# A change to a kernel

A Trainium2 kernel in raw Bass. Each change is traced through the code before it is run; then its result is given, and at the end why.

## The inputs

From the reference program:

~~~python
kernel_name = 'mk_seq_postln_d2_jaxref_r4_0a384d'
~~~

The reference program's inputs, by name, type and shape:

~~~text
L0_attn_x: float32 [4, 2048, 256]
L0_attn_qkv_w: float32 [768, 256]
L0_attn_out_w: float32 [256, 256]
L0_attn_hex_w: float32 [6, 256]
L0_attn_hamming_lambda_logit: float32 []
L0_attn_q6_w: float32 [6, 256]
L0_attn_transforms: float32 [7, 6, 6]
L0_attn_transform_weights: float32 [16, 7]
L0_attn_scale_logit: float32 []
L0_attn_sips_alpha: float32 [1]
L0_attn_sips_beta: float32 [1]
L0_ffn_kernel: float32 [256, 256]
L0_ffn_bias: float32 [256]
L0_ffn_a: float32 [256, 16]
L0_ffn_b: float32 [16, 256]
L1_attn_Wq: float32 [256, 256]
L1_attn_Wk: float32 [256, 256]
L1_attn_Wv: float32 [256, 256]
L1_attn_Wo: float32 [256, 256]
L1_ffn_W_r: float32 [256, 256]
L1_ffn_W_k: float32 [256, 256]
L1_ffn_W_v: float32 [256, 256]
L1_ffn_mu_r: float32 [256]
L1_ffn_mu_k: float32 [256]
~~~

## The kernel

This version passes the check below. Parts that the changes do not touch are left out, as marked.

~~~python
from contextlib import ExitStack
import concourse.bass as bass
from concourse import mybir
F32 = mybir.dt.float32
BF16 = mybir.dt.bfloat16
I32 = mybir.dt.int32
ACT = mybir.ActivationFunctionType
ALU = mybir.AluOpType
AX = mybir.AxisListType
B, T, D = 4, 2048, 256
H, HD = 16, 16
P = 128
DC = D // P
TG = 512
GB = T // TG
TT = TG // P
# ... lines 17 to 19 left out
NHQ = H // HQ
NF = 12
VW = 32
NS = 6
NPART = 3
QROWS = NS * HD
FROWS = NS * NF
MASKED = -1.0e30
# ... lines 28 to 31 left out
def wait(eng, sem, value, passed, apart=False):
    eng.wait_ge(sem, value)
    if apart or eng.engine in APART:
        eng.sem_inc(passed, 1)
class Count:
    CREDIT = 8
    def __init__(self, sem, passed, unit=1):
        self.sem, self.passed, self.unit = sem, passed, unit
    def start(self, eng):
        eng.sem_inc(self.sem, self.CREDIT * self.unit)
    def done(self, ins):
        ins.then_inc(self.sem, self.unit)
    def wait(self, eng, item, apart=False):
        wait(eng, self.sem, (item + (1 + self.CREDIT)) * self.unit, self.passed, apart)
class Stores:
    def __init__(self, sems, passed, n=1):
        self.sems, self.passed, self.unit = sems, passed, 16 * n
    def start(self, eng):
        for sem in self.sems:
            eng.sem_inc(sem, self.unit)
    def done(self, ins, slot):
        ins.then_inc(self.sems[slot], 16)
    def wait(self, eng, slot, use):
        wait(eng, self.sems[slot], (use + 2) * self.unit, self.passed)
# ... lines 56 to 64 left out
class Phase:
# ... lines 66 to 71 left out
    def sem(self, name):
        self.sems.append(self.nc.alloc_semaphore(f"{self.name}_{name}"))
# ... lines 74 to 77 left out
    def count(self, name, unit=1):
        return Count(self.sem(name), self.passed, unit)
    def stores(self, name, slots, n=1):
        return Stores([self.sem(f"{name}{i}") for i in range(slots)], self.passed, n)
def setup_phase(nc, kn, ins):
    with ExitStack() as ctx:
        ph = Phase(nc, ctx, "setup")
        loaded, done, exps, pe_done, pool_done = (ph.sem(n) for n in ("loaded", "done", "exps", "pe_done", "pool_done"))
        tw = ph.sb("tw", [NF, H, 7])
        tr = ph.sb("tr", [NF, 6, 7])
        mx = ph.sb("mx", [NF, H])
        sm = ph.sb("sm", [NF, H])
        prod = ph.sb("prod", [NF, H, 6, 7])
        mh = ph.sb("mh", [NF, H, 6])
        mag = ph.sb("mag", [NF, H, NF])
        rowabs = ph.sb("rowabs", [NF, H])
# ... lines 94 to 103 left out
        def _(sp):
# ... lines 105 to 113 left out
            for part in range(3):
                for half in range(B * H // 32):
# ... lines 116 to 130 left out
        def _(pe):
            pe.wait_ge(exps, 4)
            pe.matmul(kn["ps"][:, 0, 0:H], kn["ones"][0:NF, :], rowabs[:], start=True, stop=True).then_inc(pe_done, 1)
        @block.vector
        def _(dve):
# ... lines 136 to 138 left out
            ch.link(dve, dve.tensor_reduce(mx[:], tw[:], AX.X, ALU.max))
            dve.tensor_tensor(tw[:], tw[:], mx[:].unsqueeze(2).to_broadcast([NF, H, 7]), ALU.subtract).then_inc(exps, 1)
# ... lines 141 to 151 left out
            ch.link(dve, dve.tensor_reduce(sm[:], tw[:], AX.X, ALU.add))
            ch.link(dve, dve.reciprocal(sm[:], sm[:]))
            ch.link(dve, dve.tensor_tensor(tw[:], tw[:], sm[:].unsqueeze(2).to_broadcast([NF, H, 7]), ALU.mult))
            for h in range(H):
                ch.link(dve, dve.tensor_tensor(prod[:, h], tr[:], tw[:, h:h + 1, :].to_broadcast([NF, 6, 7]), ALU.mult))
            ch.link(dve, dve.tensor_reduce(mh[:], prod[:], AX.X, ALU.add))
            for h in range(H):
                ch.link(dve, dve.tensor_scalar(kn["C"][:, h, 0:6], kn["ident"][0:NF, 0:6], sc[0:NF, 6:7], None, ALU.mult))
            ch.link(dve, dve.tensor_scalar(kn["C"][:, :, 6:12], mh[:], sc[0:NF, 7:8], None, ALU.mult))
# ... lines 161 to 163 left out
            dve.tensor_reduce(rowabs[:], mag[:], AX.X, ALU.add).then_inc(exps, 1)
            dve.wait_ge(pe_done, 1)
            ch.link(dve, dve.tensor_reduce(bnd[:, 0:1], kn["ps"][:, 0, 0:H], AX.X, ALU.max))
# ... lines 167 to 184 left out
def project_phase(nc, kn, layer, w, x_d, NB=B):
    rope = layer == 1
    tiles = ([] if rope else [("g", 0)]) + [("q", 0), ("q", 1), ("k", 0), ("k", 1)] + ([] if rope else [("f", 0), ("f", 1)])
    NTL = len(tiles)
    NTB = GB * NTL
    N, NG = NB * NTB, NB * GB
    R = 4
    RP = 8 if rope else NTL
    rows_of = {"q": P, "k": P, "f": 96, "g": NF}
    V_AT = (NTL // 2 - 1, NTL - 1)
# ... lines 195 to 197 left out
    with ExitStack() as ctx:
# ... lines 199 to 211 left out
        wq_s, wk_s, wv_s = (ph.sb(n, [P, DC, D]) for n in ("wq", "wk", "wv"))
# ... lines 213 to 216 left out
        vs = ph.sb("vs", [P, 2, TT, H, VW])
# ... lines 218 to 224 left out
        else:
            w12_s, f12 = ph.sb("w12", [P, DC, NF]), ph.sb("f12", [NF, 2, TG])
        n_w = 16 * (5 if rope else 4)
        ps = kn["ps"]
        block = ctx.enter_context(nc.Block())
        def tile_of(J):
            G, j = divmod(J, NTL)
            kind, m = tiles[j]
# ... lines 233 to 244 left out
        def _(sp):
            for gq in range(GB):
                load_x(sp, 0, gq)
                if gq == 0:
                    for name, t in [("wq", wq_s), ("wk", wk_s), ("wv", wv_s)]:
# ... lines 250 to 253 left out
                    else:
                        sp.dma_start(w12_s[:], w["w12"]).then_inc(w_in, 16)
            v_out.start(sp)
            for J in range(N):
                G, b, gq, j, kind, m, n, r, rp = tile_of(J)
                low.wait(sp, J)
                if rope:
                    for q in range(NHQ):
                        row = G * D + q * (HQ * HD) + m * VW
                        sp.dma_start(kn[f"{kind}_d"][:, row:row + VW, :].rearrange("k r t -> r k t"),
                                     parts[q * VW:(q + 1) * VW, rp]).then_inc(parts_out[rp], 16)
                else:
                    per = {"g": NF, "f": H * NF}.get(kind, D)
# ... lines 267 to 269 left out
                if j == NTL - 1:
                    v_sb.wait(sp, G * 2 + 1)
                    for q in range(NHQ):
                        v_out.done(sp.dma_start(
                            kn["v_d"][b * NHQ + q, :, gq * TT:(gq + 1) * TT, :],
                            vs[:, gq % 2, :, q * HQ:(q + 1) * HQ, :].rearrange("p t h n -> p t (h n)")), gq % 2)
# ... lines 276 to 281 left out
            for J in range(N - RP, N):
# ... lines 283 to 286 left out
        def _(pool):
            for c in (low, rot):
                c.start(pool)
            for s in range(N + L_LOW):
                if rope and s < N:
# ... lines 292 to 302 left out
        def _(act):
            for c in (xt_sb, hi, v_sb, feat, sq):
                c.start(act)
            def v_half(G, half):
# ... lines 307 to 309 left out
                v_sb.done(act.activation(vs[:, G % 2, 2 * half:2 * half + 2, :, 0:HD],
                                         ps[:, VB].rearrange("p (t h d) -> p t h d", t=2, h=H), ACT.Copy))
# ... lines 312 to 316 left out
            def others(G, j):
                if j in V_AT:
                    v_half(G, V_AT.index(j))
# ... lines 320 to 324 left out
            for s in range(N + L_HI):
                if rope and 1 <= s <= N:
                    others(*divmod(s - 1, NTL))
                if s >= L_HI:
# ... lines 329 to 336 left out
                    elif kind == "g":
                        prj.wait(act, J)
                        feat.done(act.activation(f12[:, G % 2], ps[0:NF, PRJ0 + r], ACT.Tanh))
# ... lines 340 to 347 left out
        def _(pe):
# ... lines 349 to 351 left out
            def transposes(G):
                b, gq = divmod(G, GB)
# ... lines 354 to 361 left out
            for s in range(N + L_NORM):
                if s < N:
# ... lines 364 to 368 left out
                    elif j == 0:
# ... lines 370 to 377 left out
                    else:
                        for c in range(DC):
                            lhs = w12_s[:, c, :] if kind == "g" else (wq_s if kind == "q" else wk_s)[:, c, m * P:(m + 1) * P]
                            mm = pe.matmul(ps[0:n, PRJ0 + r], lhs, xt[:, u, c], start=c == 0, stop=c == DC - 1)
                    prj.done(mm)
                    if j in V_AT:
                        half = V_AT.index(j)
                        v_sb.wait(pe, G * 2 + half - 1)
                        for t in range(2 * half, 2 * half + 2):
                            for c in range(DC):
                                mm = pe.matmul(ps[:, VB, (t % 2) * D:(t % 2 + 1) * D], xt[:, u, c, t * P:(t + 1) * P], wv_s[:, c, :], start=c == 0, stop=c == DC - 1)
# ... lines 389 to 399 left out
        def _(dve):
            for c in (rest, mid, mul, nmax):
                c.start(dve)
            dve.memset(vs[:], 1.0).then_inc(ones_set, 1)
            if rope:
                dve.wait_ge(w_in, n_w)
            for s in range(N + max(L_MID, L_NORM + 1)):
                if rope and s < N and s % 2 == 1:
                    G, b, gq, *_ = tile_of(s)
                    cols = slice(gq * TG, (gq + 1) * TG)
                    prj.wait(dve, s)
                    for J in (s - 1, s):
# ... lines 412 to 415 left out
                        dve.tensor_tensor(qcos[:, r], ps[:, PRJ0 + r], cos_s[:, cols], ALU.mult)
                        mul.done(dve.tensor_tensor(qsin[:, r], ps[:, PRJ0 + other], sin_s[:, cols], ALU.mult))
                if L_REST <= s < N + L_REST:
# ... lines 419 to 424 left out
                if L_MID <= s < N + L_MID:
# ... lines 426 to 429 left out
                if rope and s > L_NORM and s % 2 == 0:
# ... lines 431 to 433 left out
                    nmax.done(dve.tensor_reduce(nrm[:, 0 if kind == "q" else 1, G:G + 1], ps[:, NORM], AX.X, ALU.max))
            if rope:
                nmax.wait(dve, N // 2 - 1)
                dve.tensor_reduce(top[:, 0:2], nrm[:], AX.X, ALU.max).then_inc(fold, 1)
# ... lines 438 to 443 left out
def load_stacks(eng, kn, layer, b, quad, c, st, sem, by_head=False):
    n = 0
    def load(stack, name, per, first, shared=False):
        nonlocal n
        wide = HQ * per
        at = b * (GB * per) + c * per if shared else b * (GB * NHQ * wide) + c * (NHQ * wide) + quad * wide
        for part in range(NPART):
# ... lines 451 to 453 left out
            src = src[:, bass.ds(at, per if shared else wide), :]
            for h in range(HQ if by_head and not shared else 1):
                if shared:
                    rows, dst = src.rearrange("s r t -> r s t"), into
                elif by_head:
# ... lines 459 to 461 left out
                if first:
                    rows = rows.to_broadcast([per, n_s, rows.shape[-1]])
                eng.dma_start(dst, rows).then_inc(sem, 16)
                n += 1
    load(st["k"], "k_d", HD, False)
    load(st["q"], "q_d", HD, True)
    if layer == 0:
        load(st["g"], "g_d", NF, False, shared=True)
        load(st["f"], "f_d", NF, True)
    return n
def even_steps():
    steps = []
    for g in range(GB):
        d = g * CB
        for kb in range(d):
            steps.append(([(g, kb, 0, 0, TG)], []))
            if kb == 0 and g % 2 == 1:
                steps.append(([(g - 1, d - 2, 2 * P, 0, 2 * P), (g, d + 2, 2 * P, 2 * P, 2 * P)], [0, 2 * P]))
        steps.append(([(g, d, 0, 0, TG)], [0]))
        steps.append(([(g, d + 3, 3 * P, 0, P), (g, d + 1, P, P, 3 * P)], [0, P]))
    return steps
def attend_phase(nc, kn, layer, w=None):
    steps = even_steps()
    NST = len(steps)
    ends = [[g for g in range(GB) if max(i for i, (ps_, _) in enumerate(steps) if any(p[0] == g for p in ps_)) == s] for s in range(NST)]
    kept_at = [sum(1 for _, m in steps[:s] if m) for s in range(NST)]
    N_SET = B * NHQ
    N = N_SET * NST
    NG = N_SET * GB
    ND = sum(1 for _, m in steps if m)
    R = 4
# ... lines 493 to 522 stand in the diff
        ones_in = ph.sem("ones_in")
        stacks_in = [ph.sem(f"stacks_in{u}") for u in range(QU)]
        qk = ph.count("qk")
        th = ph.count("th")
        ex = ph.count("ex")
        sc = ph.count("sc")
        pr = ph.count("pr")
        kept = ph.count("kept")
        pv = ph.count("pv")
        o_tr, o_rc, o_mul, o_n = (ph.count(n) for n in ("o_tr", "o_rc", "o_mul", "o_n"))
        padded = ph.sem("padded")
        o_out = ph.stores("o_out", 2, HQ)
        q_s = ph.sb("q", [SR, QU, HQ, TG], BF16)
        k_s = ph.sb("k", [SR, KU, HQ, TG], BF16)
        v_s = ph.sb("v", [P, KU, CB, HQ * VW])
        if layer == 0:
            f_s = ph.sb("f", [FR, QU, HQ, TG], BF16)
            g_s = ph.sb("g", [FR, KU, TG], BF16)
            tanh_s = ph.sb("tanh", [P, 2, HQ, TG])
        prob = ph.sb("prob", [P, R, HQ, TG])
        NTB = TG // VW
        ot_s, oq_s = (ph.sb(n, [P, 2, NTB, VW]) for n in ("ot", "oq"))
        rc_s = ph.sb("rc", [P, 2, NTB])
        on_s = ph.sb("on", [P, 2, TG])
        if layer == 0:
            w_in, x_in, ones_set = ph.sem("w_in"), [ph.sem(f"x_in{u}") for u in range(2)], ph.sem("ones_set")
            bg_ps, bg_ev = ph.count("bg_ps"), ph.count("bg_ev")
            hi, rest, mid, low = (ph.count(n) for n in ("hi", "rest", "mid", "low"))
            parts_out, v_out = ph.stores("parts_out", 2), ph.stores("v_out", 2, NHQ)
            wq_s, wk_s, wv_s = (ph.sb(n, [P, DC, D]) for n in ("wq", "wk", "wv"))
            w12_s = ph.sb("w12", [P, DC, NF])
            xt_s = ph.sb("xt", [P, 2, DC, TG])
            f12 = ph.sb("f12", [NF, 2, TG])
            raw = ph.sb("raw", [P, 2, TG])
            rem = ph.sb("rem", [P, TG])
            parts = ph.sb("parts", [P, 2, 3, TG], BF16)
            vs = ph.sb("vs", [P, 2, 2, H, VW])
        ps = kn["ps"]
        N_LOAD = NPART * (4 if layer == 0 else 2) + 2
        block = ctx.enter_context(nc.Block())
        def at(S):
            it, s = divmod(S, NST)
            return (it, s) + steps[s]
        def blocks(t, masked):
            first, step = masked[0], masked[1] - masked[0] if len(masked) > 1 else P
            return t[..., first:first + step * len(masked)].rearrange("... (m n) -> ... m n", n=step)[..., 0:P]
        @block.sync
        def _(sp):
            def load(n):
                it, c = divmod(n, GB)
                qu, ku, sem = n % QU, n % KU, stacks_in[n % QU]
                st = {"q": q_s[:, qu], "k": k_s[:, ku]}
                if layer == 0:
                    st.update(f=f_s[:, qu], g=g_s[:, ku])
                done = load_stacks(sp, kn, layer, it // NHQ, it % NHQ, c, st, sem)
                shift = st["f"][FROWS:FROWS + 3] if layer == 0 else st["q"][QROWS:QROWS + 3]
                sp.dma_start(shift, kn["shift_d"][:, it * HQ:(it + 1) * HQ, c * TG:(c + 1) * TG]).then_inc(sem, 16)
                sp.dma_start(v_s[:, ku], kn["v_d"][it, :, c * CB:(c + 1) * CB, :]).then_inc(sem, 16)
                assert done + 2 == N_LOAD
            def load_x(X):
# ... lines 583 to 590 stand in the diff
                        at_kb = gq * CB + 2 * m
                        v_out.done(sp.dma_start(kn["v_d"][b * NHQ + q, :, at_kb:at_kb + 2, :],
                                                vs[:, m, :, q * HQ:(q + 1) * HQ, :].rearrange("p t h n -> p t (h n)")), m)
                    if m == 1 and X + 2 < NX:
                        load_x(X + 2)
                else:
                    low.wait(sp, tile)
                    per = {"g": NF, "f": H * NF}.get(kind, D)
                    row = b * (GB * per) + gq * per + m * n
                    parts_out.done(sp.dma_start(kn[f"{kind}_d"][:, row:row + n, :].rearrange("k r t -> r k t"), parts[0:n, tile % 2]), tile % 2)
            def projected(X):
                for tile in (X * NTL + NTL - 2, X * NTL + NTL - 1):
                    parts_out.wait(sp, tile % 2, tile // 2)
                for m in range(2):
                    v_out.wait(sp, m, X)
            def store_o(n):
                it, g = divmod(n, GB)
                o_n.wait(sp, n)
                for h in range(HQ):
                    row = it * HQ * HD + h * HD
                    o_out.done(sp.dma_start(kn["o_d"][row:row + HD, g * TG:(g + 1) * TG], on_s[VW * h:VW * h + HD, n % 2]), n % 2)
            o_out.start(sp)
            if layer == 0:
                parts_out.start(sp)
                v_out.start(sp)
                sp.dma_start(g_s[FROWS:FROWS + 3], kn["ones_d"][:, 0:KU * TG].rearrange("p (u t) -> p u t", u=KU)).then_inc(ones_in, 16)
            else:
                sp.dma_start(k_s[QROWS:QROWS + 3], kn["ones_d"][:, 0:KU * HQ * TG].rearrange("p (u h t) -> p u h t", u=KU, h=HQ)).then_inc(ones_in, 16)
            for n in range(QU):
                load(n)
                if layer == 0 and n == 0:
                    for name, t in (("wq", wq_s), ("wk", wk_s), ("wv", wv_s), ("w12", w12_s)):
# ... lines 623 to 629 stand in the diff
                        n = it * GB + g
                        if n + QU < NG:
                            o_tr.wait(sp, n)
                            b = (n + QU) // (GB * NHQ)
                            if layer == 0 and b > 0 and (n + QU) // GB % NHQ == 0:
                                projected((b - 1) * GB + (n + QU) % GB)
# ... lines 636 to 643 stand in the diff
                o_out.wait(sp, u, NG // 2 - 1)
        @block.tensor
        def _(pe):
# ... lines 647 to 654 stand in the diff
                    if kind == "g":
                        pe.wait_ge(x_in[X % 2], 16 * (X // 2 + 1))
# ... lines 657 to 680 stand in the diff
                    n = it * GB + pieces[0][0]
                    pe.wait_ge(stacks_in[n % QU], (n // QU + 1) * (16 * N_LOAD))
                if layer == 1:
                    pr.wait(pe, 2 * S + pair - 3)
                elif pair == 0:
                    th.wait(pe, S - 1)
                for h in (2 * pair, 2 * pair + 1):
                    bank = QK0 + (h if layer == 0 else 2 * ((2 * S + pair) % 3) + h % 2)
                    for g, kb, q0, col, w in pieces:
                        n, c = it * GB + g, it * GB + kb // CB
                        keys = k_s[:, c % KU, h, (kb % CB) * P:(kb % CB + 1) * P]
                        mm = pe.matmul(ps[:, bank, col:col + w], keys, q_s[:, n % QU, h, q0:q0 + w], start=True, stop=True)
                if layer == 1 or pair == 1:
                    qk.done(mm)
            def extra(S, h):
                it, _, pieces, masked = at(S)
                sc.wait(pe, S * HQ + h - 2)
                for g, kb, q0, col, w in pieces:
                    n, c = it * GB + g, it * GB + kb // CB
                    mm = pe.matmul(ps[:, E0 + h % 2, col:col + w], g_s[:, c % KU, (kb % CB) * P:(kb % CB + 1) * P], f_s[:, n % QU, h, q0:q0 + w], start=True, stop=not masked)
                    if masked:
                        mm = pe.matmul(ps[:, E0 + h % 2, col:col + P], kn["identb"][:], kn["mask_kq"][:], start=False, stop=True)
                ex.done(mm)
            def weigh(S):
                it, s, pieces, masked = at(S)
                if layer == 0:
                    pr.wait(pe, S)
                elif masked:
                    kept.wait(pe, (it * ND + kept_at[s]) * 2 + 1)
                else:
                    pr.wait(pe, S * 2 + 1)
                for g, kb, q0, col, w in pieces:
                    n, c = it * GB + g, it * GB + kb // CB
                    if kb == 0:
                        o_tr.wait(pe, n - 2)
                        X = it - 1 if g == 0 else it
                        if g in ahead and 0 <= X < NX:
                            bg_ev.wait(pe, X * NU + ahead[g])
                    for h in range(HQ):
                        mm = pe.matmul(ps[VW * h:VW * (h + 1), O0 + n % 2, q0:q0 + w], v_s[:, c % KU, kb % CB, h * VW:(h + 1) * VW], prob[:, S % R, h, col:col + w], start=kb == 0, stop=g in ends[s] and (g, kb) == [p[:2] for p in pieces if p[0] == g][-1])
                pv.done(mm)
            scores(0, 0)
            scores(0, 1)
            for S in range(N + LAG):
                if layer == 1 and S + 1 < N:
                    scores(S + 1, 0)
                if S >= LAG:
                    weigh(S - LAG)
# ... lines 729 to 749 stand in the diff
                        low.wait(act, tile - 2 * NTL)
                    bg_ev.done(act.activation(f12[:, X % 2], ps[0:NF, bank], ACT.Tanh))
            for S in range(N + 1):
                if S < N:
                    if layer == 0:
                        qk.wait(act, S)
                        sc.wait(act, (S - 2) * HQ + HQ - 1)
                        th.done(act.activation(tanh_s[:, S % 2], ps[:, QK0:QK0 + HQ], ACT.Tanh, scale=kn["rbeta"][:, 0:1]))
                    else:
                        for pair in range(2):
                            qk.wait(act, S * 2 + pair)
                            bank = QK0 + 2 * ((2 * S + pair) % 3)
                            pv.wait(act, S - R)
                            pr.done(act.activation(prob[:, S % R, 2 * pair:2 * pair + 2], ps[:, bank:bank + 2], ACT.Exp, scale=float(HD) ** -0.5))
                if S > 0 and unit_at(S - 1) is not None:
                    feature(unit_at(S - 1))
                if S > 0 and layer == 0:
                    sc.wait(act, (S - 1) * HQ + HQ - 1)
                    pr.done(act.activation(prob[:, (S - 1) % R], prob[:, (S - 1) % R], ACT.Exp))
        @block.vector
        def _(dve):
            for c in (sc, o_tr, o_rc, o_mul, o_n, kept) + ((bg_ev,) if layer == 0 else ()):
                c.start(dve)
            dve.memset(oq_s[:], 0.0).then_inc(padded, 1)
            dve.wait_ge(padded, 1)
            if layer == 0:
# ... lines 776 to 790 stand in the diff
                    if part == 0:
                        pv.wait(dve, S)
                        o_mul.wait(dve, G - 2)
                        o_tr.done(dve.transpose(ot_s[:, v].rearrange("p b n -> p (b n)"), ps[:, O0 + v]))
                    elif part == 1:
                        o_tr.wait(dve, G)
                        o_rc.done(dve.reciprocal(rc_s[:, v], ot_s[:, v, :, HD]))
                    elif part == 2:
                        o_rc.wait(dve, G)
                        o_n.wait(dve, G - 2)
                        o_mul.done(dve.tensor_tensor(oq_s[:, v, :, 0:HD], ot_s[:, v, :, 0:HD], rc_s[:, v].unsqueeze(2).to_broadcast([P, NTB, HD]), ALU.mult))
                    else:
                        o_mul.wait(dve, G)
                        o_out.wait(dve, v, G // 2 - 1)
                        o_n.done(dve.transpose(on_s[:, v], oq_s[:, v].rearrange("p b n -> p (b n)")))
                del due[:count]
            def diagonal(S):
                masked = at(S)[3]
                for pair in range(2):
                    pr.wait(dve, S * 2 + pair)
                    block = blocks(prob[:, S % R, 2 * pair:2 * pair + 2], masked)
# ... lines 812 to 821 stand in the diff
                    sc.done(dve.scalar_tensor_tensor(prob[:, S % R, h], tanh_s[:, S % 2, h], kn["alpha"][:, 0:1],
                                                     ps[:, E0 + h % 2], ALU.mult, ALU.add))
            due = []
            for S in range(N + LAG + 1):
                if S > LAG:
                    it, s, *_ = at(S - LAG - 1)
                    due += [(S - LAG - 1, it * GB + g, part) for g in ends[s] for part in range(4)]
                if S < N and layer == 0:
                    sums(S, due)
                else:
                    if S < N and at(S)[3]:
                        diagonal(S)
                    normalise(due, len(due))
            assert not due
        if layer == 0:
            @block.gpsimd
            def _(pool):
# ... lines 839 to 846 stand in the diff
                    bg_ev.wait(pool, j)
                    parts_out.wait(pool, u, tile // 2 - 1)
                    hi.done(pool.tensor_copy(parts[0:n, u, 0], src))
                    hi.wait(pool, tile)
                    low.wait(pool, tile - 1)
                    rest.done(pool.tensor_tensor(rem[0:n], src, parts[0:n, u, 0], ALU.subtract))
                    rest.wait(pool, tile)
                    mid.done(pool.tensor_copy(parts[0:n, u, 1], rem[0:n]))
                    mid.wait(pool, tile)
                    low.done(pool.tensor_tensor(parts[0:n, u, 2], rem[0:n], parts[0:n, u, 1], ALU.subtract))
def row_max_phase(nc, kn, layer, w=None):
    SR, FR = QROWS, FROWS
    with ExitStack() as ctx:
        ph = Phase(nc, ctx, f"max{layer}")
        stacks_in, qk, th, sc, mx, nm, tp, out = (ph.sem(n) for n in ("stacks_in", "qk", "th", "sc", "mx", "nm", "tp", "out"))
        st = {"q": ph.sb("q", [SR, HQ, T], BF16), "k": ph.sb("k", [SR, HQ, T], BF16)}
        if layer == 0:
            st["f"], st["g"] = ph.sb("f", [FR, HQ, T], BF16), ph.sb("g", [FR, T], BF16)
        tanh_s = ph.sb("tanh", [P, TG])
        score = ph.sb("score", [P, TG])
        cmax = ph.sb("cmax", [P, GB])
        nmax = ph.sb("nmax", [P, HQ * KB])
        parts = ph.sb("parts", [HQ * KB, 3, P], BF16)
        rem = ph.sb("rem", [HQ * KB, P])
        flag = ph.sb("flag", [P, 1], I32)
        flagged = ph.sem("flagged")
        tiles = [("g", 0), ("q", 0), ("q", 1), ("k", 0), ("k", 1), ("f", 0), ("f", 1)] if layer == 0 else []
        NTL = len(tiles)
        NTB = GB * NTL
        rows_of = {"q": P, "k": P, "f": 96, "g": NF}
        if layer == 0:
            w_in, x_in, tile_ps, feat, split, tile_out = (ph.sem(n) for n in ("w_in", "x_in", "tile_ps", "feat", "split", "tile_out"))
            wq_s, wk_s = (ph.sb(n, [P, DC, D]) for n in ("wq", "wk"))
            w12_s, f12 = ph.sb("w12", [P, DC, NF]), ph.sb("f12", [NF, TG])
            xt_s = ph.sb("xt", [P, DC, TG])
            tparts = ph.sb("tparts", [P, 3, TG], BF16)
            trem = ph.sb("trem", [P, TG])
        ps = kn["ps"]
# ... lines 885 to 895 left out
        def _(sp):
            wide = sp.value_load(flag[0:1, 0:1], min_val=0, max_val=1)
            with sp.If(wide == 1):
                if layer == 0:
                    for name, t in (("wq", wq_s), ("wk", wk_s), ("w12", w12_s)):
                        sp.dma_start(t[:], w[name]).then_inc(w_in, 16)
                    with sp.Fori(0, B - 1) as b:
                        for gq in range(GB):
                            J0 = b * NTB + gq * NTL
                            wait(sp, split, J0 * 4 + 1, ph.passed)
                            sp.dma_start(xt_s[:], w["xt"][:, :, bass.ds((b + 1) * T + gq * TG, TG)]).then_inc(x_in, 16)
                            for t, (kind, m) in enumerate(tiles):
                                n, per = rows_of[kind], {"g": NF, "f": H * NF}.get(kind, D)
                                row = (b + 1) * (GB * per) + gq * per + m * n
                                wait(sp, split, (J0 + t) * 4 + 5, ph.passed)
                                sp.dma_start(kn[f"{kind}_d"][:, bass.ds(row, n), :].rearrange("k r t -> r k t"), tparts[0:n]).then_inc(tile_out, 16)
                    wait(sp, tile_out, (B - 1) * NTB * 16 + 16, ph.passed)
                with sp.Fori(0, B) as b:
                    with sp.Fori(0, NHQ) as quad:
                        it = b * NHQ + quad
                        wait(sp, nm, it + 1, ph.passed)
                        for c in range(GB):
                            cols = slice(c * TG, (c + 1) * TG)
                            load_stacks(sp, kn, layer, b, quad, c, {n: t[:, :, cols] if n != "g" else t[:, cols] for n, t in st.items()}, stacks_in, by_head=True)
# ... lines 920 to 924 left out
        def _(pe):
            wide = pe.value_load(flag[0:1, 0:1], min_val=0, max_val=1)
            with pe.If(wide == 1):
                if layer == 0:
                    pe.wait_ge(w_in, 48)
                    with pe.Fori(0, B - 1) as b:
                        for gq in range(GB):
                            pe.wait_ge(x_in, (b * GB + gq + 1) * 16)
                            for t, (kind, m) in enumerate(tiles):
                                n, J = rows_of[kind], b * NTB + gq * NTL + t
                                pe.wait_ge(split, J * 4 + 1)
                                if kind == "f":
                                    mm = pe.matmul(ps[0:n, 3], kn["Cq"][:].rearrange("p q e h -> p (q e h)")[:, m * n:(m + 1) * n], f12[:], start=True, stop=True)
                                else:
                                    for c in range(DC):
                                        lhs = w12_s[:, c, :] if kind == "g" else (wq_s if kind == "q" else wk_s)[:, c, m * P:(m + 1) * P]
                                        mm = pe.matmul(ps[0:n, 3], lhs, xt_s[:, c], start=c == 0, stop=c == DC - 1)
                                mm.then_inc(tile_ps, 1)
                with pe.Fori(0, B * NHQ) as it:
                    pe.wait_ge(stacks_in, (it + 1) * (16 * N_LOAD))
                    for n, (h, qb, c, w) in enumerate(chunks):
# ... lines 946 to 961 left out
        def _(act):
            wide = act.value_load(flag[0:1, 0:1], min_val=0, max_val=1)
            with act.If(wide == 1):
                if layer == 0:
                    with act.Fori(0, B - 1) as b:
                        for gq in range(GB):
                            act.wait_ge(tile_ps, b * NTB + gq * NTL + 1)
                            act.activation(f12[:], ps[0:NF, 3], ACT.Tanh).then_inc(feat, 1)
                    with act.Fori(0, B * NHQ) as it:
                        for n, (h, qb, c, w) in enumerate(chunks):
# ... lines 972 to 977 left out
        def _(dve):
            wide = dve.value_load(flag[0:1, 0:1], min_val=0, max_val=1)
            with dve.If(wide == 1):
                if layer == 0:
                    dve.sem_inc(split, 1)
                    dve.sem_inc(tile_out, 16)
                    with dve.Fori(0, B - 1) as b:
                        for gq in range(GB):
                            for t, (kind, m) in enumerate(tiles):
                                n, J = rows_of[kind], b * NTB + gq * NTL + t
# ... lines 988 to 992 left out
                                dve.tensor_copy(tparts[0:n, 0], src).then_inc(split, 1)
                                dve.wait_ge(split, J * 4 + 2)
                                dve.tensor_tensor(trem[0:n], src, tparts[0:n, 0], ALU.subtract).then_inc(split, 1)
                                dve.wait_ge(split, J * 4 + 3)
                                dve.tensor_copy(tparts[0:n, 1], trem[0:n]).then_inc(split, 1)
                                dve.wait_ge(split, J * 4 + 4)
                                dve.tensor_tensor(tparts[0:n, 2], trem[0:n], tparts[0:n, 1], ALU.subtract).then_inc(split, 1)
                dve.sem_inc(mx, 1)
                dve.sem_inc(nm, 1)
                with dve.Fori(0, B * NHQ) as it:
                    n_row = 0
                    for n, (h, qb, c, w) in enumerate(chunks):
# ... lines 1005 to 1012 left out
                        dve.tensor_reduce(cmax[:, c:c + 1], src, AX.X, ALU.max).then_inc(mx, 1)
                        dve.wait_ge(mx, it * NCH + n + 2)
                        if c == qb // (TG // P):
                            row = h * KB + qb
                            dve.tensor_reduce(nmax[:, row:row + 1], cmax[:, 0:c + 1], AX.X, ALU.max).then_inc(sc, 1)
# ... lines 1018 to 1030 left out
class Norm:
    def __init__(self, ph, name, slots=2):
        self.slots = slots
        self.st = ph.sb(f"{name}_st", [P, slots, TT, 6])
        self.mv = ph.sb(f"{name}_mv", [P, slots, TT, 2])
        self.sd = ph.sb(f"{name}_sd", [P, slots, TT])
        self.rs = ph.sb(f"{name}_rs", [P, slots, TT])
        self.nb = ph.sb(f"{name}_nb", [P, slots, TT])
        self.stats, self.agg, self.root, self.inv, self.shift, self.out = (
            ph.count(f"{name}_{n}") for n in ("stats", "agg", "root", "inv", "shift", "out"))
    def start(self, dve=None, act=None):
        for eng, counts in ((dve, (self.stats, self.agg, self.inv, self.shift, self.out)), (act, (self.root,))):
            if eng is not None:
                for c in counts:
                    c.start(eng)
    def take(self, dve, g, u, rows, wait_row):
        self.out.wait(dve, g - self.slots)
# ... lines 1048 to 1051 left out
        self.stats.wait(dve, g, apart=True)
# ... lines 1053 to 1073 left out
def over_groups(eng, order, do):
    ahead = 3
    for at in range(B * GB + ahead):
        for step in order:
            g = at - int(step[0])
            if 0 <= g < B * GB:
                do(step[1:], g // GB, g % GB, g)
def middle_phase(nc, kn, w, x_d, out_d):
    NG, N = B * GB, 4 * B * GB
    QU, R, RP = 3, 4, 8
    Y, XT, PRJ, VB, NORM = 0, 2, 4, 6, 7
    with ExitStack() as ctx:
# ... lines 1086 to 1105 left out
        vs = ph.sb("vs", [P, 2, TT, H, VW])
        nrm, top = ph.sb("nrm", [P, 2, NG]), ph.sb("top", [P, 8])
        ps = kn["ps"]
# ... lines 1109 to 1113 left out
        def halves(t):
            return [slice(0, 2), slice(2, 4)][t]
# ... lines 1116 to 1119 left out
        def _(sp):
            def load(g):
                b, gq = divmod(g, GB)
                sp.dma_start(o_s[:, g % QU], kn["o_d"][b * D:(b + 1) * D, gq * TG:(gq + 1) * TG].rearrange("(c p) t -> p c t", p=P)).then_inc(o_in[g % QU], 16)
                sp.dma_start(xs[:, g % QU], rows(x_d, g)).then_inc(x_in[g % QU], 16)
            def store(J):
                g, (kind, m) = J // 4, (("q", 0), ("q", 1), ("k", 0), ("k", 1))[J % 4]
                low.wait(sp, J)
                for q in range(NHQ):
                    row = g * D + q * (HQ * HD) + m * VW
# ... lines 1130 to 1143 left out
            for i in range(NG + 3):
# ... lines 1145 to 1156 left out
                if has(i - 2):
                    g = i - 2
                    v_sb.wait(sp, g * 2 + 1)
                    for q in range(NHQ):
                        v_out.done(sp.dma_start(
                            kn["v_d"][g // GB * NHQ + q, :, g % GB * TT:(g % GB + 1) * TT, :],
                            vs[:, g % 2, :, q * HQ:(q + 1) * HQ, :].rearrange("p t h n -> p t (h n)")), g % 2)
            for J in range(N - RP, N):
# ... lines 1165 to 1169 left out
        def _(pe):
            for c in (y1, t1_ps, y2, t2_ps, prj, v_ps, norm):
                c.start(pe)
            def token_rows(bank, lhs, rhs, half):
                for t in range(2 * half, 2 * half + 2):
                    for c in range(DC):
                        mm = pe.matmul(ps[:, bank, (t % 2) * D:(t % 2 + 1) * D], lhs[:, c, t * P:(t + 1) * P], rhs[:, c, :], start=c == 0, stop=c == DC - 1)
# ... lines 1177 to 1184 left out
            def project(J):
                g, kind, m = J // 4, wq if J % 4 < 2 else wk, J % 2
                mul.wait(pe, J // 2 * 2 - 1)
                for c in range(DC):
                    mm = pe.matmul(ps[:, PRJ + m], kind[:, c, m * P:(m + 1) * P], xt2[:, g % 2, c], start=c == 0, stop=c == DC - 1)
                prj.done(mm)
# ... lines 1191 to 1201 left out
            for i in range(NG + 3):
                g = i - 2
                if has(g):
# ... lines 1205 to 1207 left out
                    project(4 * g)
                    project(4 * g + 1)
# ... lines 1210 to 1222 left out
                if has(g):
                    project(4 * g + 2)
# ... lines 1225 to 1230 left out
                if has(g):
                    project(4 * g + 3)
# ... lines 1233 to 1242 left out
        def _(act):
# ... lines 1244 to 1261 left out
            def values(g, half):
# ... lines 1263 to 1265 left out
                v_sb.done(act.activation(vs[:, g % 2, 2 * half:2 * half + 2, :, 0:HD],
                                         ps[:, VB].rearrange("p (t h d) -> p t h d", t=2, h=H), ACT.Copy))
# ... lines 1268 to 1310 left out
        def _(dve):
# ... lines 1312 to 1315 left out
            dve.memset(vs[:], 1.0).then_inc(ones_set, 1)
            def turn(J):
                g, r, m = J // 4, J % R, J % 2
                cols = slice(g % GB * TG, (g % GB + 1) * TG)
# ... lines 1320 to 1324 left out
                dve.tensor_tensor(qcos[:, r], ps[:, PRJ + m], cos_s[:, cols], ALU.mult)
                mul.done(dve.tensor_tensor(qsin[:, r], ps[:, PRJ + 1 - m], sin_s[:, cols], ALU.mult))
# ... lines 1327 to 1330 left out
            def largest(g, which):
                norm.wait(dve, g * 2 + which)
                nmax.done(dve.tensor_reduce(nrm[:, which, g:g + 1], ps[:, NORM], AX.X, ALU.max))
# ... lines 1334 to 1377 left out
            dve.tensor_reduce(top[:, 0:2], nrm[:], AX.X, ALU.max).then_inc(fold, 1)
# ... lines 1379 to 1416 left out
def post1_phase(nc, kn, w, x_d, out_d):
    NG, QU = B * GB, 4
    Y1, XT0, RB, KV = 0, 2, 4, 6
    with ExitStack() as ctx:
# ... lines 1421 to 1444 left out
        ps = kn["ps"]
# ... lines 1446 to 1450 left out
        def two(half):
            return slice(2 * half, 2 * half + 2)
        @block.sync
        def _(sp):
            def load(g):
                b, gq = divmod(g, GB)
# ... lines 1457 to 1476 left out
        def _(pe):
            for c in (y1, xt_ps, k_ps, r_ps, v_ps):
                c.start(pe)
            def token_rows(bank, lhs, rhs, half):
                for t in range(2 * half, 2 * half + 2):
                    for c in range(DC):
                        mm = pe.matmul(ps[:, bank, (t % 2) * D:(t % 2 + 1) * D], lhs[:, c, t * P:(t + 1) * P], rhs[:, c, :], start=c == 0, stop=c == DC - 1)
# ... lines 1484 to 1549 left out
        def _(dve):
# ... lines 1551 to 1556 left out
            def mixed(which, done, before, last, g):
                for c in range(DC):
                    xt_sb.wait(dve, g * DC + c)
                    before.wait(dve, g * DC + c)
                    last()
# ... lines 1562 to 1619 left out
def two_blocks(nc, a, out):
    with ExitStack() as ctx:
# ... lines 1622 to 1625 left out
        kn = {
            "ps": ctx.enter_context(nc.psum_tensor("ps", [P, 8, TG], F32)),
# ... lines 1628 to 1630 left out
            "C": sb("C", [NF, H, NF]), "Cq": sb("Cq", [NF, NHQ, NF, HQ]), "w4": sb("w4", [P, DC, D]),
            "alpha": sb("alpha", [P, 1]), "rbeta": sb("rbeta", [P, 1]), "wide": sb("wide", [P, 2]), "eps": sb("eps", [P, 1]),
            "q_d": dram("q_parts", [3, B * GB * D, TG], BF16), "k_d": dram("k_parts", [3, B * GB * D, TG], BF16),
            "f_d": dram("f_parts", [3, B * GB * H * NF, TG], BF16), "g_d": dram("g_parts", [3, B * GB * NF, TG], BF16),
            "v_d": dram("v_ones", [B * NHQ, P, KB, HQ * VW]), "shift_d": dram("shift", [3, B * H, T], BF16),
# ... lines 1636 to 1640 left out
        with nc.Block() as block:
            @block.sync
            def _(sp):
                for i, name in enumerate(("ident", "ones", "keep")):
                    sp.dma_start(kn[name][:], a["consts"][i]).then_inc(const_in, 16)
                for i, name in enumerate(("identb", "headsum", "mask_kq", "mask_qk")):
# ... lines 1647 to 1664 left out
def kernel(**inputs):
# ... lines 1666 to 1676 left out
    behind = _np.where(r[:, None] > r[None, :], MASKED, 0.0).astype(_np.float32)
    inv_freq = _np.float32(1.0) / _np.power(_np.float32(10000.0), _np.arange(0, HD, 2, dtype=_np.float32) / _np.float32(HD))
# ... lines 1679 to 1682 left out
    def halves(a):
        return a.reshape(NHQ, HQ, 2, HD // 2, D).transpose(2, 0, 3, 1, 4).reshape(D, D)
    def by_row(a):
        return a.reshape(NHQ, HQ, HD, D).transpose(0, 2, 1, 3).reshape(D, D)
# ... lines 1687 to 1689 left out
    arrays = {
        "consts": _np.stack([eye, _np.ones((P, P), _np.float32), keep]),
        "constsb": _np.stack([eye, headsum, behind, behind.T]).astype(_md.bfloat16),
# ... lines 1693 to 1699 left out
        "tw": spread(x["L0_attn_transform_weights"], NF),
# ... lines 1701 to 1714 left out
~~~

## The check

Each version is built for the chip and then run in the instruction-level simulator with its race detector on. The run must end, and the outputs must be finite and agree with the reference within bounds. A version can fail by a data race, a semaphore race, a deadlock, NaN or inf, wrong values, a read of memory that it has not written, or a refusal by the build. The simulator fills memory that was never written with NaN and refuses most reads of bytes that still belong to an earlier tile.

## Change 1, to the kernel above

~~~diff
--- before.py
+++ after.py
@@ -493,30 +493,30 @@
     LAG = 2
     QU, KU = 3, 6
     QK0, E0, O0 = 0, 4, 6
-    tiles = [("g", 0), ("q", 0), ("q", 1), ("k", 0), ("k", 1), ("f", 0), ("f", 1)]
+    tiles = [("g", 0), ("q", 0), ("k", 0), ("f", 0), ("f", 1), ("q", 1), ("k", 1)]
     NTL = len(tiles)
-    kinds = tiles + [("v", 0), ("v", 1)]
-    NU = len(kinds)
     NX = (B - 1) * GB if layer == 0 else 0
-    plan = ["9a 9b", "12a 12b 12b 13a", "13b 14a 14b 15a", "15b 16a 16b 19a", "24a 24b 24b 25a", "25b 26a", "26b 27a", "27b 28a 28b 29a", "29b 30a 30b 31a"]
-    slots = {}
-    for u, places in enumerate(plan):
-        places = places.split()
-        for i, p in enumerate(places):
-            slots.setdefault(p, []).append((u, i, i == len(places) - 1))
-    bank_of = {u: O0 + (1 if 1 <= u <= 3 else 0) for u in range(NU)}
-    behind = {0: 0, 1: 1, 4: 2}
-    ahead = {2: 0, 3: 3, 0: 8}
-    def pieces(S, place):
+    plan = [("g", 0, None, "9a 9b"), ("q", 0, 0, "12b 13a"), ("q", 0, 1, "13b 14a"), ("k", 0, 0, "14b 15a"), ("k", 0, 1, "15b 16a"),
+            ("f", 0, None, "16b 19a"), ("f", 1, None, "19b 20a"), ("q", 1, 0, "24b 25a"), ("q", 1, 1, "25b 26a"), ("k", 1, 0, "26b 27a"),
+            ("k", 1, 1, "27b 28a"), ("v", 0, 0, "28b 29a"), ("v", 0, 1, "29b 30a"), ("v", 1, 0, "30b 31a"), ("v", 1, 1, "31b 32a")]
+    NU = len(plan)
+    places = {p: (u, i) for u, (_, _, _, both) in enumerate(plan) for i, p in enumerate(both.split())}
+    behind = {0: 0, 1: 1, 7: 2}
+    ahead = {2: 0, 3: 6, 0: 14}
+    def piece_at(S, place):
         it, s = divmod(S, NST)
-        return [(it * NU + u, i, last) for u, i, last in slots.get(f"{s}{place}", [])] if 0 <= it < NX else []
+        if not 0 <= it < NX or f"{s}{place}" not in places:
+            return None
+        u, i = places[f"{s}{place}"]
+        return it * NU + u, i
     def unit_at(S):
-        ended = [j for j, i, last in pieces(S, "a") + pieces(S, "b") if last]
+        ended = [found[0] for found in (piece_at(S, "a"), piece_at(S, "b")) if found and found[1] == 1]
         return ended[0] if ended else None
     def unit(j):
         X, u = divmod(j, NU)
-        kind, m = kinds[u]
-        return X, kind, m, X * NTL + u, {"q": P, "k": P, "f": 96, "g": NF, "v": P}[kind], bank_of[u]
+        kind, m, half, _ = plan[u]
+        tile = X * NTL + tiles.index((kind, m)) if kind != "v" else None
+        return X, kind, m, half, tile, {"q": P, "k": P, "f": 96, "g": NF, "v": P}[kind], O0 + (1 if 1 <= u <= 6 else 0)
     SR, FR = (QROWS, FROWS + 3) if layer == 0 else (QROWS + 3, 0)
     with ExitStack() as ctx:
         ph = Phase(nc, ctx, f"att{layer}")
@@ -583,8 +583,10 @@
                 b, gq = X // GB + 1, X % GB
                 sp.dma_start(xt_s[:, X % 2], w["xt"][:, :, b * T + gq * TG:b * T + (gq + 1) * TG]).then_inc(x_in[X % 2], 16)
             def store_unit(j):
-                X, kind, m, tile, n, bank = unit(j)
+                X, kind, m, half, tile, n, bank = unit(j)
                 b, gq = X // GB + 1, X % GB
+                if half == 0:
+                    return
                 if kind == "v":
                     bg_ev.wait(sp, j)
                     for q in range(NHQ):
@@ -623,7 +625,8 @@
                         sp.dma_start(t[:], w[name]).then_inc(w_in, 16)
                     load_x(0)
                     load_x(1)
-            for S in range(N + 8):
+            BACK = 14 if layer == 0 else 7
+            for S in range(N + BACK):
                 if 4 <= S < N + 4:
                     it, s, *_ = at(S - 4)
                     for g in ends[s]:
@@ -636,8 +639,8 @@
                             load(n + QU)
                 if 5 <= S < N + 5 and unit_at(S - 5) is not None:
                     store_unit(unit_at(S - 5))
-                if 7 <= S < N + 7:
-                    it, s, *_ = at(S - 7)
+                if S >= BACK:
+                    it, s, *_ = at(S - BACK)
                     for g in ends[s]:
                         store_o(it * GB + g)
             for u in range(2):
@@ -647,8 +650,8 @@
             for c in (qk, ex, pv) + ((bg_ps,) if layer == 0 else ()):
                 c.start(pe)
             pe.wait_ge(ones_in, 16)
-            def project(j, i, done):
-                X, kind, m, tile, n, bank = unit(j)
+            def project(j, i):
+                X, kind, m, half, tile, n, bank = unit(j)
                 if i == 0:
                     if j == 0:
                         pe.wait_ge(w_in, 64)
@@ -657,24 +660,23 @@
                     bg_ev.wait(pe, j - 1)
                     if j % NU in behind:
                         o_tr.wait(pe, X * GB + behind[j % NU])
-                half, c = divmod(i, DC)
-                cols = slice(half * D, (half + 1) * D)
                 if kind == "f":
                     cols = slice(i * D, (i + 1) * D)
                     mm = pe.matmul(ps[0:n, bank, cols], kn["Cq"][:].rearrange("p q e h -> p (q e h)")[:, m * n:(m + 1) * n], f12[:, X % 2, cols], start=True, stop=True)
                 elif kind == "g":
-                    mm = pe.matmul(ps[0:n, bank], w12_s[:, c, :], xt_s[:, X % 2, c], start=c == 0, stop=c == DC - 1)
-                elif kind == "v":
-                    at_t = slice((2 * m + half) * P, (2 * m + half + 1) * P)
-                    mm = pe.matmul(ps[:, bank, cols], xt_s[:, X % 2, c, at_t], wv_s[:, c, :], start=c == 0, stop=c == DC - 1)
+                    mm = pe.matmul(ps[0:n, bank], w12_s[:, i, :], xt_s[:, X % 2, i], start=i == 0, stop=i == DC - 1)
                 else:
-                    lhs = (wq_s if kind == "q" else wk_s)[:, c, m * P:(m + 1) * P]
-                    mm = pe.matmul(ps[0:n, bank, cols], lhs, xt_s[:, X % 2, c, cols], start=c == 0, stop=c == DC - 1)
-                if done:
+                    cols = slice(half * D, (half + 1) * D)
+                    if kind == "v":
+                        lhs, rhs = xt_s[:, X % 2, i, (2 * m + half) * P:(2 * m + half + 1) * P], wv_s[:, i, :]
+                    else:
+                        lhs, rhs = (wq_s if kind == "q" else wk_s)[:, i, m * P:(m + 1) * P], xt_s[:, X % 2, i, cols]
+                    mm = pe.matmul(ps[0:n, bank, cols], lhs, rhs, start=i == 0, stop=i == DC - 1)
+                if i == 1:
                     bg_ps.done(mm)
-            def pieces_at(S, place):
-                for j, i, last in pieces(S, place):
-                    project(j, i, last)
+            def piece(S, place):
+                if piece_at(S, place):
+                    project(*piece_at(S, place))
             def scores(S, pair):
                 it, _, pieces, _ = at(S)
                 if pieces[0][1] == 0 and pair == 0:
@@ -729,21 +731,21 @@
                 if layer == 0 and S < N:
                     extra(S, 0)
                     extra(S, 1)
-                    pieces_at(S, "a")
+                    piece(S, "a")
                     if S + 1 < N:
                         scores(S + 1, 0)
                 if S + 1 < N:
                     scores(S + 1, 1)
                 if layer == 0 and S < N:
                     extra(S, 2)
-                    pieces_at(S, "b")
+                    piece(S, "b")
                     extra(S, 3)
         @block.scalar
         def _(act):
             for c in (th, pr):
                 c.start(act)
             def feature(j):
-                X, kind, m, tile, n, bank = unit(j)
+                X, kind, m, half, tile, n, bank = unit(j)
                 if kind == "g":
                     bg_ps.wait(act, j)
                     if X >= 2:
@@ -776,15 +778,16 @@
                 dve.memset(vs[:], 1.0).then_inc(ones_set, 1)
                 dve.wait_ge(ones_set, 1)
             def evict(j):
-                X, kind, m, tile, n, bank = unit(j)
+                X, kind, m, half, tile, n, bank = unit(j)
+                cols = slice(None) if half is None else slice(half * D, (half + 1) * D)
                 if kind == "v":
                     bg_ps.wait(dve, j)
                     v_out.wait(dve, m, X - 1)
-                    bg_ev.done(dve.tensor_copy(vs[:, m, :, :, 0:HD], ps[:, bank].rearrange("p (t h d) -> p t h d", t=2, h=H)))
+                    bg_ev.done(dve.tensor_copy(vs[:, m, half, :, 0:HD], ps[:, bank, cols].rearrange("p (h d) -> p h d", h=H)))
                 elif kind != "g":
                     bg_ps.wait(dve, j)
                     low.wait(dve, tile - 2)
-                    bg_ev.done(dve.tensor_copy(raw[0:n, tile % 2], ps[0:n, bank]))
+                    bg_ev.done(dve.tensor_copy(raw[0:n, tile % 2, cols], ps[0:n, bank, cols]))
             def normalise(due, count):
                 for S, G, part in due[:count]:
                     v = G % 2
@@ -812,10 +815,13 @@
                     kept.done(dve.tensor_tensor(block, block, kn["keep"][:].unsqueeze(1).unsqueeze(1).to_broadcast([P, 2, len(masked), P]), ALU.min))
             def sums(S, due):
                 pv.wait(dve, S - R)
+                copied = unit_at(S)
+                if copied is not None and unit(copied)[1] == "g":
+                    copied = None
                 for h in range(HQ):
-                    if h == 0 and unit_at(S) is not None:
-                        evict(unit_at(S))
-                    if h == 2:
+                    if h == 0 and copied is not None:
+                        evict(copied)
+                    if h == 2 and copied is None:
                         normalise(due, 1)
                     th.wait(dve, S)
                     ex.wait(dve, S * HQ + h)
@@ -839,8 +845,8 @@
                 for c in (hi, rest, mid, low):
                     c.start(pool)
                 for j in range(NX * NU):
-                    X, kind, m, tile, n, bank = unit(j)
-                    if kind == "v":
+                    X, kind, m, half, tile, n, bank = unit(j)
+                    if kind == "v" or half == 0:
                         continue
                     u = tile % 2
                     src = f12[:, X % 2] if kind == "g" else raw[0:n, u]
~~~

### Trace

1. The diff, hunk by hunk.
- Tables: `tiles` becomes g,q0,k0,f0,f1,q1,k1. `plan` holds 15 units of two pieces; q, k and v units carry a half. `behind`/`ahead` get new indices, and banks are 6 (u0, u7..14) and 7 (u1..6).
- `store_unit` returns for half 0.
- SP: `BACK` is 14 in layer 0 and 7 in layer 1, for the loop length and `store_o`.
- `project`: one matmul per piece; `bg_ps.done` at i==1.
- PE call sites are renamed; ACT's `feature` only unpacks `half` as well.
- For q, k and v units `evict` copies one half into `raw` or `vs`.
- `sums`: `normalise(due, 1)` runs only when nothing is copied.
- Pool skips half 0.

2. Steps. `even_steps` gives: g0 at steps 0,1,3; g1 at 2..8; g2 at 9..18 and 20; g3 at 19..33. NST=34 and `ends` are 3, 8, 20, 33. `weigh(S - LAG)` puts g0 (bank 6) in PE iterations 2..5, g1 (bank 7) in 4..10, g2 (bank 6) in 11..22, g3 (bank 7) in 21..35, and the next g0 at 36.

3. Do units clobber an O bank? u0 sits at 9a,9b in bank 6, after g0 and before 11. `behind[0]=0` waits for its transpose, and `ahead[2]=0` makes weigh(9) wait for `bg_ev` of u0. u1..6 span 12b..20a in bank 7: `behind[1]=1` waits for g1, and `ahead[3]=6` holds weigh(19) in iteration 21. u7..14 span 24b..32a in bank 6: `behind[7]=2` waits for g2, and `ahead[0]=14` with X=it-1 holds weigh at 36. No foreign matmul falls in a unit's bank between its pieces.

4. Can half 1's `start=True` harm half 0? The Trainium skill's PSUM page says the flag clears written bits over the whole bank, not data. Half 0 is already complete, and `bg_ev.wait(pe, j - 1)` at i==0 has it copied out. The same wait keeps the PE write from meeting the DVE read in that bank. An f unit makes two self-contained matmuls of 256 columns, neither accumulating later, so its first half keeps its data.

5. Deadlock between evict and extras? DVE evicts at h==0, before sc(S,0); `extra(S, 2)` waits for sc(S,0). A copied unit ending in place "b" would therefore hang. The ends are 13a,14a,15a,16a,19a,20a,25a,26a,...,32a, all "a", which is issued after `extra(S, 1)`. That extra waits only for sc(S*4-1), from the previous step. Only g ends at 9b, and `copied = None` with the ACT path covers it. A piece with i==1 has no wait of its own. A start at 13b waits for bg_ev(u1), given at DVE step 13 before sc(13,0), so it is met.

6. Place keys: all thirty strings are distinct, in unit order. `piece_at` returns a non-empty tuple, so its truth test is sound even for (0, 0). In layer 1 NX=0 gives None.

7. Postponed normalise. g0 enters `due` at DVE 6: parts at 6,7,8,9 (9 is g, so not blocked). g1 enters at 11: parts at 11,12, copies at 13..16, then 17,18. g2 enters at 23: 23,24, copies at 25..32, then 33,34. g3 enters at 36: 36..39. The next g0 enters at 40. The queue never backs up past a new entry. Transposes happen at 6, 11, 23, 36, ahead of PE's needs at 9a, 12b, 24b and later.

8. Does SP stall on a late `o_n`? `store_o` comes at S=17, 22, 34, 47 against o_n at DVE 9, 18, 34, 39. At S=34 SP waits for DVE step 34. That step needs stacks of n=4, loaded at SP 12, and `o_out` of G=0, issued at SP 17. Loads of n=5 (SP 24) and n=6 (SP 37, needed at step 43) are in time. DVE part 3 of G=4 at 43 needs G=2's store at SP 34; G=5 at 52 needs G=3's at 47. For it≥12, g1's part 3 falls at relative 14 and the store it needs at relative 13, whose own waits reach only DVE 11. No cycle. The last store falls at N-1+14, inside `range(N + BACK)`; layer 1 ends at N+6, also inside.

9. Tile indices. Plan order follows the new `tiles`, so Pool meets 0,1,2,... per X when half 0 is skipped, and its item counts stay aligned. DVE evicting tile 3 at 19 needs low(1). Tile 5 at 25 needs low(3), which needs tile 1's store, at SP 19. Tile 6 at 27 needs low(4), which needs tile 2's store, at SP 21. SP up to there waits for DVE 18 at most, so these close. Pool reads both halves of `raw` after bg_ev of the half-1 unit, which counts half 0 too. Half 0 of a new tile waits for `low` of tile-2, and so for every earlier reader of that slot.

10. Values. `vs[:, m, half, :, 0:HD]` is [P,16,16] and takes 256 PSUM columns as (h d). lhs is the token block (2m+half)*P, matching the old t index. The SP store on half 1 waits for bg_ev(j), covering both halves, and `v_out` counts once per m and X. Both halves wait for X-1 before writing, which protects the previous store. `load_x(X + 2)` follows the v m=1 half-1 unit, the last unit of the plan, so no later reader of `xt_s` exists; q1 and k1 precede v.

11. `projected(X)` waits for tiles 5 and 6 of X, one per slot, and both v slots. The tightest case is load(19), at SP 41 relative to it=3, needing X=3, whose last store is issued at SP 37. All required stores are already issued, so that wait ends.

12. `f12`: `feature` for X≥2 waits for low(tile-14), and `bg_ps` of the g unit follows the older f matmuls, which complete in program order. f units run after bg_ev of u0. The f tiles moving ahead of q1 and k1 changes no row: `row` uses kind and m.

13. `bg_ev` comes from ACT (u0) and DVE (the rest). Each unit's projection waits for the previous increment, including the initial credit (item -1), so the increments are ordered and no wait can be met by the wrong one. Removed names `kinds`, `slots` and `pieces()` have no printed remaining use; `pieces` in `scores` is a local. `tile` is None only for v, whose branches never use it.

14. Forecast: no hang, race or wrong index was found. The riskiest access is the half-unit matmul restarting a bank that DVE reads, closed by `bg_ev.wait(pe, j - 1)`; next is the SP wait for `o_n` at S=34, covered by BACK=14. The version is expected to pass.

Verdict before the run: it passes the check (chance of passing: 88 in 100).

### Result

The version passed the check. It also gave the right result on a Trainium2 chip.

## Why change 1 passed

A near version failed with a data race:

~~~text
PsumBankConflict: PSUM bank conflict (core 0): PE WRITE(ps) and the earlier DVE READ(ps) both use PSUM bank 7, partitions 0-31, and nothing orders them: the earlier instruction is DVE instruction #190 and engine PE is only synchronized with DVE instructions through #189.
Prior Instruction I-23994 : DVE TensorCopy wait:S[att0_low]>=8 out=[dt.float32@att0_raw_set+512:[[1024, 128], [1, 256]]] in=[dt.float32@ps_set+3584:[[4096, 128], [1, 256]]]  update:S[att0_bg_ev]++1
[cut]
~~~

From that version to this one (the hunks that bear on the fault; 3 others are left out):

~~~diff
--- before.py
+++ after.py
@@ -497,13 +497,20 @@
     NTL = len(tiles)
     NX = (B - 1) * GB if layer == 0 else 0
-    plan = [("g", 0, None, 9), ("q", 0, 0, 12), ("q", 0, 1, 13), ("k", 0, 0, 14), ("k", 0, 1, 15), ("f", 0, None, 16), ("f", 1, None, 19),
-            ("q", 1, 0, 24), ("q", 1, 1, 25), ("k", 1, 0, 26), ("k", 1, 1, 27), ("v", 0, 0, 28), ("v", 0, 1, 29), ("v", 1, 0, 30), ("v", 1, 1, 31)]
+    plan = [("g", 0, None, "9a 9b"), ("q", 0, 0, "12b 13a"), ("q", 0, 1, "13b 14a"), ("k", 0, 0, "14b 15a"), ("k", 0, 1, "15b 16a"),
+            ("f", 0, None, "16b 19a"), ("f", 1, None, "19b 20a"), ("q", 1, 0, "24b 25a"), ("q", 1, 1, "25b 26a"), ("k", 1, 0, "26b 27a"),
+            ("k", 1, 1, "27b 28a"), ("v", 0, 0, "28b 29a"), ("v", 0, 1, "29b 30a"), ("v", 1, 0, "30b 31a"), ("v", 1, 1, "31b 32a")]
     NU = len(plan)
-    slots = {at_step: u for u, (_, _, _, at_step) in enumerate(plan)}
+    places = {p: (u, i) for u, (_, _, _, both) in enumerate(plan) for i, p in enumerate(both.split())}
     behind = {0: 0, 1: 1, 7: 2}
     ahead = {2: 0, 3: 6, 0: 14}
+    def piece_at(S, place):
+        it, s = divmod(S, NST)
+        if not 0 <= it < NX or f"{s}{place}" not in places:
+            return None
+        u, i = places[f"{s}{place}"]
+        return it * NU + u, i
     def unit_at(S):
-        it, s = divmod(S, NST)
-        return it * NU + slots[s] if 0 <= it < NX and s in slots else None
+        ended = [found[0] for found in (piece_at(S, "a"), piece_at(S, "b")) if found and found[1] == 1]
+        return ended[0] if ended else None
     def unit(j):
         X, u = divmod(j, NU)
@@ -651,11 +658,8 @@
                     if kind == "g":
                         pe.wait_ge(x_in[X % 2], 16 * (X // 2 + 1))
+                    bg_ev.wait(pe, j - 1)
                     if j % NU in behind:
-                        bg_ev.wait(pe, j - 1)
                         o_tr.wait(pe, X * GB + behind[j % NU])
-                    else:
-                        bg_ev.wait(pe, j - 2)
                 if kind == "f":
-                    bg_ev.wait(pe, j - 1 if i or m else j - 2)
                     cols = slice(i * D, (i + 1) * D)
                     mm = pe.matmul(ps[0:n, bank, cols], kn["Cq"][:].rearrange("p q e h -> p (q e h)")[:, m * n:(m + 1) * n], f12[:, X % 2, cols], start=True, stop=True)
@@ -812,5 +816,5 @@
             def sums(S, due):
                 pv.wait(dve, S - R)
-                copied = unit_at(S - 1) if S > 0 else None
+                copied = unit_at(S)
                 if copied is not None and unit(copied)[1] == "g":
                     copied = None
~~~

The most fragile place is a tile now copied out in two halves from one PSUM bank. `unit` puts units 1 to 6 in bank 7, so PE can start half 1 while DVE still reads half 0. At `i == 0`, `bg_ev.wait(pe, j - 1)` holds PE until the previous unit's copy has ended.

The near version waited only for `j - 2`, except for units in `behind` and, through a wait of their own, the second matmul of unit 5 and both of unit 6, the f units. Its message shows that gap. `low>=8` is `tile - 2 + 9` with tile 1. Offset 3584 is 7*512, and 256 columns are read, so this is the copy of q's half 0, unit 1. The PE writer is likely unit 2, half 1; the message does not name it. PE was ordered only through DVE #189, the instruction before that copy.

The message shows the rule: accesses by two engines to one bank and 32-partition quadrant must be ordered. The Trainium skill's PSUM page agrees, disjoint columns included.

The stricter wait could block PE. It does not, because copied units end in place "a", before `extra(S, 2)`, and DVE now evicts `unit_at(S)` before its first sum.

The trace in hindsight. The forecast was right. Step 4 decided it: it names `bg_ev.wait(pe, j - 1)` as what keeps the PE write from the DVE read, the very wait the near version weakened. Step 5 shows that this wait does not hang. Recounted: 34 steps per set, ends 3, 8, 20 and 33, stores at SP 17, 22, 34 and 47, and copies at 13 to 16, 19, 20 and 25 to 32 all hold. Step 2 rests on `CB`, whose definition is left out; 4 fits the printed pieces. The simulator and chip runs settle the doubts about SP waiting at 34 and about postponed normalisation for this version.

To carry over. When a change splits a PSUM bank's result into parts copied out separately, check that each new PE write waits for the previous part's copy even when the columns are disjoint. Then check that this copy can finish without anything PE issues after that wait.
